# A change to a kernel

A Trainium2 kernel in raw Bass. Each change is traced through the code before it is run; then its result is given, and at the end why.

## The inputs

From the reference program:

~~~python
kernel_name = 'mk_gps_d1_gnn_r8_c30f04'
~~~

The reference program's inputs, by name, type and shape:

~~~text
x: float32 [1250, 512]
src: int32 [20000]
dst: int32 [20000]
L0_gnn_eps: float32 []
L0_gnn_W1: float32 [512, 1024]
L0_gnn_b1: float32 [1024]
L0_gnn_g1: float32 [1024]
L0_gnn_be1: float32 [1024]
L0_gnn_W2: float32 [1024, 512]
L0_gnn_b2: float32 [512]
L0_gnn_g2: float32 [512]
L0_gnn_be2: float32 [512]
L0_mix_Wq: float32 [512, 512]
L0_mix_bq: float32 [512]
L0_mix_Wk: float32 [512, 512]
L0_mix_bk: float32 [512]
L0_mix_Wv: float32 [512, 512]
L0_mix_bv: float32 [512]
L0_mix_Wp: float32 [512, 512]
L0_mix_bp: float32 [512]
L0_ffn_hash_proj: float32 [4, 512, 64]
L0_ffn_W1: float32 [64, 512, 256]
L0_ffn_W2: float32 [64, 256, 512]
~~~

## The kernel

This version passes the check below. Parts that the changes do not touch are left out, as marked.

~~~python
import concourse.bass as bass
from concourse import mybir
from contextlib import ExitStack
import math
F32 = mybir.dt.float32
I32 = mybir.dt.int32
U32 = mybir.dt.uint32
BF16 = mybir.dt.bfloat16
F16 = mybir.dt.float16
F32R = mybir.dt.float32r
ALU = mybir.AluOpType
ACT = mybir.ActivationFunctionType
AX = mybir.AxisListType
N = 1250
NT = 10
D = 512
HID = 1024
NE = 20000
ET = 157
WIN = 28
WMAX, KSLOT = 44, 960
OHG = 4
SPREAD = 15
BATCH = [(0, 1), (1, 3), (3, 6), (6, 10)]
NX, NY = 6, 4
CH = [(0, 418), (418, 416), (834, 416)]
NEXP = 64
CAP = 156
FILL = 10
def rows(i):
    return min(128, N - 128 * i)
def window(t, m):
    a, b = 128 * t, min(128 * (t + m), NE)
    sigma = math.sqrt(128 * m) * N * max(a + b, 256) / (NE * NE)
    return 2 * math.ceil((N * (b * b - a * a) / (NE * NE) + 2 + 6 * sigma) / 2)
def edge_groups():
    best, pick = [0.0] * (ET + 1), [None] * ET
    for t in reversed(range(ET)):
        for m in range(1, min(4, ET - t) + 1):
            w = window(t, m)
            work = m * (33 + w) + 2 * (16 + w) + (best[t + m])
            if w <= WMAX and 5 * m * w <= KSLOT // 2 and (pick[t] is None or work < best[t]):
                best[t], pick[t] = work, (t, m, w)
    out, t = [], 0
    while t < ET:
        out.append(pick[t])
        t += pick[t][1]
    return out
GRP = edge_groups()
NG = len(GRP)
def front_schedule():
    due = []
    def at(t, *step):
        due.append((t, len(due), step))
    begin, pair, unit, turn = 12.0, 6.0, 2.7, 1.5
    spent = 0
    at(11.2, "prep", 0)
    at(17.0, "prep", 1)
    work = [m * (33 + w) + 2 * (16 + w) for _, m, w in GRP]
    for g, w in enumerate(work):
        t = 13.6 + 96 * spent / sum(work)
        spent += w
        at(t - 2.3, "oh", g)
        at(t, "atm", g)
        at(t + 0.8, "ata", g)
    for i in range(NT):
        at(8.3 + 1.7 * i, "st", i)
    for q, (a, b) in enumerate(BATCH):
        at(8.3 + 1.7 * (b - 1) + 0.5, "sq", q)
        at(8.3 + 1.7 * (b - 1) + 0.9, "rr", q)
    for i in range(NT):
        k = begin + pair * i
        xt = k - (3.0 if i else 1.5)
        at(xt - 1.2, "xn", i)
# ... lines 75 to 132 left out
LATE = 3
GROUPS = [(0, 4), (4, 8), (8, NT)]
ARGMAX = [(0, 3), (3, 6), (6, 8), (8, NT)]
def route_order():
    order = [("lgp", i) for i in range(5)]
    for i in range(NT):
        order += [("lgp", i)] if i >= 5 else []
        order += [("lgt", i), ("lgc", i)]
        order += [("am", q) for q, (_, e) in enumerate(ARGMAX) if e == i + 1]
    for i in range(NT):
        order += [("rt", i), ("xac", i)]
    return order + [("pick",)]
def bank_plan(order):
    filled, plan = [0] * 8, {}
    def fill(key, *banks):
        for b in banks:
            filled[b] += 1
        plan[key] = [(b, filled[b]) for b in banks]
# ... lines 151 to 203 left out
def expert_order():
    order = [("tr", 0)]
    for r in range(32):
        order += [("tr", r + 1)] if r + 1 < 32 else []
        order.append(("up", r))
        order += [("down", r - 1)] if r >= 2 else []
        order.append(("hid", r))
        order += [("down", 0)] if r == 0 else []
    return order + [("down", 31)]
def eviction_order():
    order = expert_order()
    for r in range(32 - LATE, 31):
        order.remove(("down", r))
        order.insert(order.index(("hid", r + 1)) + 1, ("down", r))
    return order
def gnn_mix_moe(nc, x_in, edg_in, chk_in, wcol_in, low_in, w1g, w2g, wqkvp, hp_in, vec_in, brow_in, cst_in, we_in, out):
    xn_d = nc.dram_tensor("xn_rows", [N, D], F32, kind="Internal").ap()
    xx_d = nc.dram_tensor("xx_rows", [N, D], F32, kind="Internal").ap()
    y_d = nc.dram_tensor("y_rows", [2 * N, D], F32, kind="Internal").ap()
    with ExitStack() as ctx:
        def sb(name, shape, dt=F32):
            return ctx.enter_context(nc.sbuf_tensor(name, shape, dt))
        def sem(name):
            return ctx.enter_context(nc.semaphore("s_" + name))
        mm, transpose = nc.tensor.matmul, nc.tensor.transpose
        V, A, G = nc.vector, nc.scalar, nc.gpsimd
        SPLIT, END = 20240, 44204
        cuts = [0, 5000, 10000, SPLIT, 27896, 32896, 36992, END]
        with ExitStack() as names:
            ROUND = [names.enter_context(nc.sbuf_tensor(f"ROUND_{q}", [128, cuts[q + 1] - cuts[q]], F32R))
# ... lines 234 to 236 left out
        def big(first, size):
            return BIG1[:, first:first + size] if first < SPLIT else BIG2[:, first - SPLIT:first - SPLIT + size]
        def rounded(first, size):
            q = max(k for k in range(len(ROUND)) if cuts[k] <= first)
            return ROUND[q][:, first - cuts[q]:first - cuts[q] + size]
        def by(ap, k):
            return ap.rearrange("p (k n) -> p k n", k=k)
        XA = sb("XA", [128, NT, D])
        CST = sb("CST", [128, 743])
        VEC = sb("VEC", [128, 45])
        XG4 = sb("XG4", [128, D])
        KSUM = sb("KSUM", [128, D])
        KVB = sb("KVB", [128, 4, 128])
        KSB = sb("KSB", [128, 4, 128])
        KS32 = sb("KS32", [128, 4, 32])
        EDG = sb("EDG", [128, 2, ET], I32)
        LOROW = sb("LOROW", [1, NG], I32)
        FLAG = sb("FLAG", [1, 4])
        FLAGI = sb("FLAGI", [1, 4], I32)
        EST = sb("EST", [128, 4])
        DC = sb("DC", [128, 2])
        IC = sb("IC", [128, 2], I32)
        ST = sb("ST", [128, NT, 6])
        MV = sb("MV", [128, NT, 2])
        RR = sb("RR", [128, NT])
        NM = sb("NM", [128, NT])
        RP1 = sb("RP1", [128, NT])
        BST = sb("BST", [128, 2, 3, 6])
        BMV = sb("BMV", [128, 2, 8])
        NBQ = sb("NBQ", [128, 4])
        BQ1 = sb("BQ1", [128, 4])
        OPE = sb("OPE", [128, 1])
        EPS = sb("EPS", [128, 1])
        TRIB = sb("TRIB", [128, 128], BF16)
        ONEB = sb("ONEB", [128, 128], BF16)
        TIDX = sb("TIDX", [128, 32], I32)
        SCIDX = sb("SCIDX", [128, 32], I32)
        PS = ctx.enter_context(nc.psum_tensor("PS", [128, 8, 512], F32))
        IDN = CST[:, 0:128]
        TRI = CST[:, 128:256]
        IOTA = CST[:, 256:544]
        BD = CST[:, 544:672]
        VAL = CST[:, 672:682]
        AID = CST[:, 682:702]
        ONE = CST[:, 742:743]
# ... lines 282 to 285 left out
        XT, HTL, HTH = by(big(XT0, 5000), 4), by(rounded(XT0, 5000), 4), by(rounded(XT0 + 5000, 5000), 4)
        HTHf = HTH.bitcast(F32)
        XN, XNL, XNH = by(big(XN0, 5120), NT), by(rounded(XN0, 5120), NT), by(rounded(XN0 + 5120, 5120), NT)
        XNHf, XNLf = XNH.bitcast(F32), XNL.bitcast(F32)
        AT16 = by(big(AT0, 6250).bitcast(F16), NT)
        ATR = [rounded(AT0 + 6400 + 418 * s, 418) for s in range(3)]
        QT = by(big(QT0, 5000), 4)
        QZL, QZH = by(rounded(QT0, 5000), 4), by(rounded(RW0, 5000), 4)
        QZHf = QZH.bitcast(F32)
        GTS = by(big(KK0, 2048), 4)
        TMP = by(big(TM0, 2048), 4)
        WV = by(big(TM0, 2048), 4)
        WK, WQ = by(big(RW0, 2048), 4), by(big(RW0 + 2048, 2048), 4)
        PHI = [TMP[:, 0, :], TMP[:, 2, :], big(KK0, 512), big(KK0 + 512, 512)]
        BK, BP = big(BR0, 512), KSB[:, :, :].rearrange("p r e -> p (r e)")
        KEYOH = by(big(XT0 + 5000, OHG * KSLOT // 2).bitcast(F16), OHG)
        SRCOH = big(XT0 + 7240, OHG * 256).bitcast(F16).rearrange("p (g m w) -> p g m w", g=OHG, m=4)
        KEYF, SMF, NSM = (big(XT0 + 8264 + ET * q, ET) for q in range(3))
        IOTA16 = big(XT0 + 5000 + OHG * KSLOT // 2, NT * WMAX // 2).bitcast(F16)
        DIF = by(big(XT0 + 8884, 512).bitcast(F16), 8)
        WP = by(big(OH0, 2048), 4)
        CHK, WCOL = by(big(KK0, 2 * ET).bitcast(I32), 2), big(KK0 + 3 * ET, ET)
        SELB = big(XT0 + 9868, 128)
        KBI, REL, ORD = (big(XT0 + 9396 + ET * q, ET) for q in range(3))
        FRWi = big(KK0 + 2 * ET, ET)[0:1, :].bitcast(I32)
        ZR = [XG4[:, 0:418], KVB[:, :, :].rearrange("p r e -> p (r e)")[:, 0:418], XG4[:, 0:418]]
        ML, MH = by(rounded(AT0, 2048), 4), by(rounded(AT0 + 2048, 2048), 4)
# ... lines 313 to 318 left out
        H1, H1L = [big(a, N) for a in H1AT], [rounded(a, N) for a in H1AT]
        H1HAT = [AT0 + 4 * N, AT0 + 5 * N, BR0, BR0 + N, SPLIT - N, 10124, 10124 + N, 10124 + 2 * N]
        H1H = [rounded(a, N) for a in H1HAT]
        H1Hf = [a.bitcast(F32) for a in H1H]
        H2 = by(big(XT0, 5000), 4)
        HPX = by(big(XT0 + 5000, 1028), 4)
        HP = HPX[:, :, 0:256]
        ZERO = KVB[:, :, :].rearrange("p r e -> p (r e)")
        XNF = XN
        GXW = big(TM0, 512)
        OHW = big(TM0 + 512, 256)
        IOTAW = IOTA[:, 0:250]
        TM2 = by(big(41088, 2048), 4)
        RB = big(43136, 1024)
        RT = big(XT0, 4608)
        LG = big(41232, 2560).rearrange("p (a e) -> p a e", a=4 * NT)
        WIN1, WIN2 = (big(43792 + 160 * q, 160).rearrange("p (i a b) -> p i a b", i=NT, a=4) for q in range(2))
        IOTB, REV = big(44112, 32).bitcast(BF16), big(44144, 32).bitcast(BF16)
        AHL = big(44176, 20).bitcast(BF16)
        AHI, ALO = AHL[:, 0:20], AHL[:, 20:40]
        S1 = big(18316, 1924)
        off = [0]
        def scr(n):
            off[0] += n
            return S1[:, off[0] - n:off[0]]
        IOTAQ = scr(64).bitcast(F16)
        BEFORE = scr(16).rearrange("p (a b) -> p a b", a=4)
        SAME = scr(20)
        MX, IR, RANK = scr(40), scr(40), scr(40)
        PICK = scr(80).rearrange("p (i k h) -> p i k h", i=NT, k=2)
        REST = scr(20)
        SEL = scr(10).bitcast(BF16)
        SELI, ODDI = scr(20).bitcast(I32), scr(20).bitcast(I32)
        ODD, SIGN, BASE, PAIR = scr(20), scr(20), scr(20), scr(20)
        RAW, POSf, QS = scr(20), scr(20), scr(20)
        NM2, RSTD, VHX = scr(NT), scr(32), scr(32)
        BSX = scr(12).rearrange("p (j a) -> p j a", j=2)
        MVX = scr(4).rearrange("p (j a) -> p j a", j=2)
        SHX, NWT = scr(2).bitcast(I32), scr(2)
        FIRST = scr(1)
        QP = scr(10).bitcast(F16)
        OHS = scr(320).bitcast(BF16).rearrange("p (i e) -> p i e", i=NT)
        EQB = scr(768).bitcast(BF16).rearrange("p (a e) -> p a e", e=NEXP)
        OHE = RT[:, 0:640].bitcast(BF16).rearrange("p (i k e) -> p i k e", i=NT, k=2)
        PRD = RT[:, 640:1920].rearrange("p (i k e) -> p i k e", i=NT, k=2)
        LQ = RT[:, 1920:3200].bitcast(BF16).rearrange("p (a q) -> p a q", a=20)
        RP, RPH, RPL = (RT[:, 3200 + 320 * q:3520 + 320 * q].bitcast(BF16).rearrange("p (a r) -> p a r", a=20)
                        for q in range(3))
        VIDX = RT[:, 4200:4264].rearrange("p (a r) -> p a r", a=2)
        XG = [TM2[:, 0, :], TM2[:, 1, :], TM2[:, 2, :], XG4[:, :], big(4608, D), big(5120, D)]
        HG = S1[:, 900:1412].rearrange("p (s d) -> p s d", s=2)
        HT = TM2[:, 3, :].rearrange("p (s d) -> p s d", s=2)
        XTT = [a[:, :, :].rearrange("p r e -> p (r e)") for a in (KSB, KVB)]
        YS = [RB[:, 0:512], RB[:, 512:1024], KSUM[:, :], big(4096, D)]
        YL = big(20240, 10240).rearrange("p (i a d) -> p i a d", i=NT, a=2)
        HOT = by(rounded(KK0, 1250 * LATE), LATE)
        YHI, YLO = (by(rounded(36992 + 512 * LATE * q, 512 * LATE), LATE) for q in range(2))
        LTK, LTQ = big(36992 + 1024 * LATE, LATE), by(big(36992 + 1025 * LATE, 5 * LATE), LATE)
        yv = y_d.rearrange("(t a) d -> t a d", a=2)
        ring = [big(q, 2048) for q in [6028, 8076, 14220, 16268, *W2AT, 10124, 12172, *range(20240, 30481, 2048)]]
        ring += [XA[:, 4 * q:4 * q + 4, :].rearrange("p i d -> p (i d)") for q in range(2)]
        ring += [big(0, 2048), big(2048, 2048)]
        NR = len(ring)
        NPR = NR // 2
        HALVED = [NPR, 31]
        def slot(e):
            return e if e < NR else slot(2 * ((e - NR) // 2) + (e - NR) % 2)
        order = front_schedule()
        plan = bank_plan(order)
        ro = expert_order()
        def at_of(key):
            return plan[key][0]
        full = [sem(f"full{b}") for b in range(8)]
        moved = [sem(f"moved{b}") for b in range(8)]
        sd_row = [sem(f"d_row{i}") for i in range(NT)]
        sd_edg, sd_cst, sd_vec, sd_brow, sd_w1, sd_hp, sd_yz, sd_out = (
            sem("d_" + n) for n in ("edg", "cst", "vec", "brow", "w1", "hp", "yz", "out"))
        sd_w2 = [sem(f"d_w2{q}") for q in range(2)]
        sd_w = {n: sem("d_w" + n) for n in "kvqp"}
        sd_we = [sem(f"d_we{q}") for q in range(NPR)]
        sd_half, sd_xal = sem("d_half"), sem("d_xal")
        sd_xx = [sem(f"d_xx{g}") for g in range(len(GROUPS))]
        sd_xg = [sem(f"d_xg{q}") for q in range(NX)]
        sd_ys = [sem(f"d_ys{q}") for q in range(NY)]
        (s_pool, s_key, s_dif, s_oh, s_soa, s_sod, s_koh, s_st, s_sq, s_rr, s_xn, s_xh, s_xl, s_res0, s_kr, s_ke,
         s_phi, s_ksum, s_g, s_ope, s_qr, s_qe, s_q, s_atr, s_agg, s_hth, s_htl, s_qz, s_qzl,
         s_kvt, s_mh) = (
            sem(n) for n in ("pool", "key", "dif", "oh", "soa", "sod", "koh", "st", "sq", "rr", "xn", "xh", "xl", "res0",
                             "kr", "ke", "phi", "ksum", "g", "ope", "qr", "qe", "q", "atr",
                             "agg", "hth", "htl", "qz", "qzl", "kvt", "mh"))
        s_hot, s_xz = sem("hot"), sem("xz")
        (s_link, s_w1h, s_w1s, s_w2s, s_nv, s_ns, s_nb, s_relu, s_h1h, s_h1s, s_xst, s_rstd, s_nm, s_sel, s_par, s_lgz, s_ohs, s_lq,
         s_tidx, s_res, s_most) = (
            sem(n) for n in ("link", "w1h", "w1s", "w2s", "nv", "ns", "nb", "relu", "h1h", "h1s", "xst", "rstd", "nm", "sel",
                             "par", "lgz", "ohs", "lq", "tidx", "res", "most"))
        fu = {n: sem("fu_" + n) for n in
              ("load", "idx", "w", "row", "xt", "xc", "up", "gelu", "down", "yc", "sc", "xg", "ys", "hid", "dve", "tab", "end", "nrm", "fin", "drop", "dy")}
        ra = {n: sem("ra_" + n) for n in ("one", "sum", "end", "x", "t", "u", "s")}
        ra.update({n: fu[n] for n in ("idx", "row", "dve")})
        M2 = CAP - 64
        EX = big(20240, 2048)
# ... lines 420 to 425 left out
        XRAW = big(26660, D)[0:M2, :]
        DROP, DIDX = big(27172, 20), big(27192, 20).bitcast(I32)
        IT, IS = big(26640, 1)[0:M2, :].bitcast(I32), big(26641, 1)[0:M2, :].bitcast(I32)
        DSTC, SRCC = EDG[:, 1, :], EDG[:, 0, :]
        NKEY = {"key": 1, "bad": 2, "flag": 3}
        TILES = [0] + [t + m for t, m, _ in GRP]
        SRC_ON_ACT = [g % 3 != 0 for g in range(NG)]
        def stored(sems, last, n):
            return [(sems[q % n], 16 * (q // n + 1)) for q in range(max(0, last - n + 1), last + 1)]
        LAST = [(31 - LATE - q) // NY + 1 for q in range(NY)]
        def conv_free(j):
            if j % NT == NT - 1:
                b, use = plan["agg", j // NT][3]
                return full[b], use
            return s_agg, (j // NT) * (NT - 1) + j % NT + 1
        def end_of_experts(eng):
            b, use = at_of(("down", 31))
            eng.wait_ge(full[b], use)
            for sm, value in stored(sd_ys, 31 - LATE, NY):
                eng.wait_ge(sm, value)
        def tensor(pe):
            def products(o, ah, al, bh, bl, first, last):
                mm(o, ah, bh, start=first, stop=False)
                mm(o, ah, bl, start=False, stop=False)
                return mm(o, al, bh, start=False, stop=last)
            def bank(key):
                b, use = at_of(key)
                if use > 1:
                    pe.wait_ge(moved[b], use - 1)
                return b, use
# ... lines 456 to 612 left out
            def rows_of_x(f):
                pe.wait_ge(s_res0, NT)
                for g, (a, e) in enumerate(GROUPS):
                    b, use = bank(("xat", f, g))
                    for i in range(a, e):
                        ins = transpose(PS[:, b, 128 * (i - a):128 * (i - a) + rows(i)], XA[0:rows(i), i, 128 * f:128 * f + 128],
                                        IDN[0:rows(i), 0:rows(i)])
                    ins.then_inc(full[b], 1)
            for t in range(4):
# ... lines 622 to 638 left out
                if t == 1:
# ... lines 640 to 642 left out
                    for k in range(4):
                        ins = mm(PS[:, b, 0:256], XG4[:, 0:128], HP[:, k, :], start=(k == 0), stop=(k == 3))
                    ins.then_inc(full[b], 1)
            rows_of_x(3)
# ... lines 647 to 696 left out
            for step in ro:
# ... lines 698 to 700 left out
                if kind == "tr":
                    pe.wait_ge(sd_xg[r % NX], 16 * (r // NX + 1))
                    for k in range(4):
                        ins = transpose(PS[:, b, 128 * k:128 * k + 128], XG[r % NX][:, 128 * k:128 * k + 128], IDN)
                elif kind == "up":
                    bt, ut = at_of(("tr", r))
# ... lines 707 to 737 left out
            for i in range(NT + 1):
                for j, ts in ((i, range(LATE - 1)), (i - 1, range(LATE - 1, LATE))):
                    if 0 <= j < NT:
                        n, (b, use) = rows(j), at_of(("fin", j))
                        for t in ts:
# ... lines 743 to 746 left out
                            if j == 0:
                                pe.wait_ge(s_hot, t + 1)
                                bd, ud = at_of(("down", 32 - LATE + t))
                                pe.wait_ge(moved[bd], ud)
                            mm(PS[0:n, b, :], HOT[:, t, 128 * j:128 * j + n], YHI[:, t, :], start=(t == 0), stop=False)
                            ins = mm(PS[0:n, b, :], HOT[:, t, 128 * j:128 * j + n], YLO[:, t, :], start=False,
                                     stop=(t == LATE - 1))
                        if j < i:
                            ins.then_inc(full[b], 1)
        def vector(dve):
            done = [0]
            def link(ins):
                done[0] += 1
                ins.then_inc(s_link, 1)
                dve.wait_ge(s_link, done[0])
# ... lines 762 to 766 left out
            for step in order:
# ... lines 768 to 796 left out
                elif kind == "st":
                    i, n = step[1], rows(step[1])
                    dve.wait_ge(sd_row[i], 16)
                    link(V.bn_stats(ST[0:n, i, :], XA[0:n, i, :]))
                    V.bn_aggr(MV[0:n, i, :], ST[0:n, i, :]).then_inc(s_st, 1)
                elif kind == "rr":
# ... lines 803 to 936 left out
                elif kind == "pa":
                    i, n, (b, use) = step[1], rows(step[1]), at_of(("p", step[1]))
                    dve.wait_ge(full[b], use)
                    V.scalar_tensor_tensor(XA[0:n, i, :], XA[0:n, i, :], RP1[0:n, i:i + 1], PS[0:n, b, :], ALU.mult,
                                           ALU.add).then_inc(moved[b], 1)
                elif kind == "w1l":
# ... lines 943 to 945 left out
            def residual(i):
                n, (b, use) = rows(i), at_of(("p", i))
                dve.wait_ge(moved[b], use)
                V.scalar_tensor_tensor(XA[0:n, i, :], XA[0:n, i, :], NM[0:n, i:i + 1], BP[0:n, :], ALU.add,
                                       ALU.add).then_inc(s_res0, 1)
            def norm(t, s, m, key, buf, gam, bet):
# ... lines 952 to 981 left out
            def add_x(f):
                for g, (a, e) in enumerate(GROUPS):
                    o, w = 128 * a, min(128 * e, N) - 128 * a
                    b, use = at_of(("xat", f, g))
                    dve.wait_ge(full[b], use)
                    dve.wait_ge(s_relu, 9 + f if f < 3 else 12 + g)
                    V.tensor_tensor(H2[:, f, o:o + w], H2[:, f, o:o + w], PS[:, b, 0:w], ALU.add).then_inc(moved[b], 1)
# ... lines 989 to 1080 left out
            dve.wait_ge(moved[b], use)
            V.tensor_scalar(TIDX[:, :], SCIDX[:, :], 1, None, ALU.arith_shift_right).then_inc(s_tidx, 1)
            b, use = at_of("most")
            dve.wait_ge(full[b], use)
# ... lines 1085 to 1087 left out
            def spread(p):
                for j in range(2):
                    r = 2 * p + j
                    dve.wait_ge(sd_xg[r % NX], 16 * (r // NX + 1))
                    V.bn_stats(BSX[:, j, :], XG[r % NX]).then_inc(s_xst, 1)
                    dve.wait_ge(s_xst, r + 1)
                    ins = V.bn_aggr(MVX[:, j, :], BSX[:, j, :])
                link(ins)
                link(V.tensor_scalar(VHX[:, 2 * p:2 * p + 2], MVX[:, :, 1], 1e-5, 0.5, ALU.add, ALU.mult))
            def root(p):
                v, y = VHX[:, 2 * p:2 * p + 2], RSTD[:, 2 * p:2 * p + 2]
                link(V.tensor_scalar(SHX, v.bitcast(I32), 1, None, ALU.arith_shift_right))
                link(V.tensor_scalar(y.bitcast(I32), SHX, -1.0, float(0x5f3759df - 2 ** 22 - 2 ** 31), ALU.mult, ALU.add))
                for q in range(3):
                    link(V.tensor_tensor(NWT, y, y, ALU.mult))
                    link(V.tensor_tensor(NWT, NWT, v, ALU.mult))
                    ins = V.scalar_tensor_tensor(y, NWT, 1.5, y, ALU.subtract, ALU.mult)
                    if q < 2:
                        link(ins)
                ins.then_inc(s_rstd, 1)
            spread(0)
            root(0)
            for step in eviction_order():
                kind, r, (b, use) = step[0], step[1], at_of(step)
                if kind == "hid":
                    dve.wait_ge(full[b], use)
                    if r >= 2:
                        bd, ud = at_of(("down", r - 2))
                        dve.wait_ge(full[bd], ud)
                    V.tensor_copy(HT[:, r % 2, :], PS[:, b, 0:256]).then_inc(moved[b], 1)
                    if r == 0:
                        spread(1)
                    if r % 2 == 0 and r // 2 + 1 < 16:
                        root(r // 2 + 1)
                    elif r % 2 == 1 and r // 2 + 2 < 16:
                        spread(r // 2 + 2)
                elif kind == "down":
                    dve.wait_ge(full[b], use)
                    t = r - (32 - LATE)
                    if r >= NY:
                        dve.wait_ge(sd_ys[r % NY], 16 * min(r // NY, LAST[r % NY]))
                    if t >= 0:
                        link(V.tensor_tensor(YS[r % NY], PS[:, b, :], XG[r % NX], ALU.add))
                        link(V.tensor_scalar(YHI[:, t, :], YS[r % NY], 0.5, None, ALU.mult))
                        V.scalar_tensor_tensor(YLO[:, t, :], YS[r % NY], 0.5, YHI.bitcast(F32)[:, t, :], ALU.mult,
                                               ALU.subtract).then_inc(moved[b], 1)
                    else:
                        V.tensor_tensor(YS[r % NY], PS[:, b, :], XG[r % NX], ALU.add).then_inc(moved[b], 1)
                    if r == 31 - 2 * LATE:
                        link(V.tensor_copy(LTK, TIDX[:, 32 - LATE:32]))
                        link(V.scalar_tensor_tensor(LTQ, IOTA[:, 0:5].unsqueeze(1).broadcast_to([128, LATE, 5]), -250.0,
                                                    LTK.unsqueeze(2).broadcast_to([128, LATE, 5]), ALU.mult, ALU.add))
                    if 32 - 2 * LATE <= r < 32 - LATE:
                        t = r - (32 - 2 * LATE)
                        V.tensor_tensor(HOT[:, t, :].rearrange("p (q w) -> p q w", q=5),
                                        IOTA[:, 0:250].unsqueeze(1).broadcast_to([128, 5, 250]),
                                        LTQ[:, t, :].unsqueeze(2).broadcast_to([128, 5, 250]), ALU.is_equal).then_inc(s_hot, 1)
            dve.wait_ge(s_res, 1)
            most = dve.value_load(FLAGI[0:1, 1:2], min_val=0, max_val=2 * N)
            with dve.If(most >= 64):
                end_of_experts(dve)
                full_dve(dve)
            dve.wait_ge(s_nm, NT)
            link(V.tensor_scalar(NM2, NM[:, :], -2.0, None, ALU.mult))
            for i in range(NT + 1):
                if i < NT:
                    n = rows(i)
                    dve.wait_ge(sd_row[i], 32)
                    done[0] += 1
                    V.scalar_tensor_tensor(YL[0:n, i, 0, :], YL[0:n, i, 0, :], NM2[0:n, i:i + 1], YL[0:n, i, 1, :], ALU.add,
                                           ALU.add).then_inc(s_link, 1)
                if i > 0:
                    n, (b, use) = rows(i - 1), at_of(("fin", i - 1))
                    y = YL[0:n, i - 1, 0, :]
                    dve.wait_ge(full[b], use)
                    dve.wait_ge(s_link, done[0] - (1 if i < NT else 0))
                    V.scalar_tensor_tensor(y, y, 0.5, PS[0:n, b, :], ALU.mult, ALU.add).then_inc(s_res, 1)
        def scalar(act):
            act.dma_start(CST[:, :], cst_in[:, 0:743]).then_inc(sd_cst, 16)
            act.dma_start(WK, wqkvp[0].rearrange("(k p) n -> p k n", p=128)).then_inc(sd_w["k"], 16)
            act.dma_start(VEC[:, :], vec_in[:, :]).then_inc(sd_vec, 16)
            act.dma_start(BK, brow_in[:, 0:512]).then_inc(sd_brow, 16)
            act.dma_start(BP, brow_in[:, 512:1024]).then_inc(sd_brow, 16)
            act.dma_start(SELB, cst_in[:, 743:871]).then_inc(sd_brow, 16)
            act.dma_start(WQ, wqkvp[2].rearrange("(k p) n -> p k n", p=128)).then_inc(sd_w["q"], 16)
            act.dma_start(WP, wqkvp[3].rearrange("(k p) n -> p k n", p=128)).then_inc(sd_w["p"], 16)
            for step in order:
                kind = step[0]
                if kind == "sq":
                    q = slice(*BATCH[step[1]])
                    act.wait_ge(s_st, BATCH[step[1]][1])
                    if step[1] == 0:
                        act.wait_ge(s_pool, 2)
                    A.activation(RR[:, q], MV[:, q, 1], ACT.Sqrt, bias=EPS[:, 0:1]).then_inc(s_sq, 1)
                elif kind == "xn":
                    i, n = step[1], rows(step[1])
                    act.wait_ge(s_rr, 1 + sum(i >= b for _, b in BATCH[:-1]))
                    A.activation(XN[0:n, i, :], XA[0:n, i, :], ACT.Identity, bias=NM[0:n, i:i + 1],
                                 scale=RR[0:n, i:i + 1]).then_inc(s_xn, 1)
                elif kind == "xtc":
                    i, n, (b, use) = step[1], rows(step[1]), at_of(("xt", step[1]))
                    act.wait_ge(full[b], use)
                    pv = PS[:, b, :].rearrange("p (k n) -> p k n", k=4)[:, :, 0:n]
# ... lines 1191 to 1272 left out
            def norm(t, m, buf):
                act.wait_ge(s_nv, t + 1)
                A.activation(m[:, 3:4], m[:, 2:3], ACT.Sqrt).then_inc(s_ns, 1)
                act.wait_ge(s_nb, t + 1)
                for a, e in GROUPS if t == 11 else [(0, NT)]:
                    part = buf[:, 128 * a:min(128 * e, N)]
                    A.activation(part, part, ACT.Relu, bias=m[:, 7:8], scale=m[:, 5:6]).then_inc(s_relu, 1)
# ... lines 1280 to 1298 left out
            for step in route_order():
# ... lines 1300 to 1307 left out
                elif kind == "xac":
                    i, n, (b, use) = step[1], rows(step[1]), at_of(("rt", step[1]))
                    act.wait_ge(full[b], use)
                    act.wait_ge(s_nm, NT)
                    A.activation(XA[0:n, i, :], PS[0:n, b, :], ACT.Identity, bias=NM[0:n, i:i + 1]).then_inc(moved[b], 1)
                    act.wait_ge(moved[b], use)
                    act.dma_start(xx_d[128 * i:128 * i + n, :], XA[0:n, i, :]).then_inc(sd_xx[i // 4], 16)
            A.activation(FIRST, EPS[:, 0:1], ACT.Gelu)
            for step in ro:
# ... lines 1317 to 1344 left out
        def gpsimd(pool):
# ... lines 1346 to 1348 left out
            G.memset(ONEB[:, :], 1.0).then_inc(s_pool, 1)
            G.memset(KVB[:, 0, :], 1.0).then_inc(s_pool, 1)
            for step in order:
                kind = step[0]
                if kind == "phi":
                    i, n = step[1], rows(step[1])
                    u = PHI[i % 4][0:n, :]
                    pool.wait_ge(s_phi, i + 1)
                    if i == 0:
                        G.tensor_copy(KSUM[:, :], u).then_inc(s_ksum, 1)
                    else:
                        pool.wait_ge(s_ksum, i)
                        G.tensor_tensor(KSUM[0:n, :], KSUM[0:n, :], u, ALU.add).then_inc(s_ksum, 1)
                elif kind == "wide":
                    pool.wait_ge(s_key, NKEY["flag"])
                    far = pool.value_load(FLAGI[0:1, 0:1], min_val=0, max_val=2000)
                    with pool.If(far >= WIN):
                        wide_pool(pool)
            b, use = at_of(("m", 3))
            pool.wait_ge(full[b], use)
            G.memset(ZERO, 0.0).then_inc(s_pool, 1)
            G.memset(XG4[:, 128:512], 0.0)
            G.memset(XG4[:, 0:128], 1.0 / D).then_inc(s_pool, 1)
            b, use = at_of(("h1", 7, 2))
            pool.wait_ge(full[b], use)
            G.memset(HPX[:, :, 256:257], -1.0 / D).then_inc(s_pool, 1)
            def gather_pair(r):
                G.indirect_dma_start(out=XG[r % NX], out_offset=None, in_=xx_d[:, :],
                                     in_offset=bass.IndirectOffsetOnAxis(ap=TIDX[:, r:r + 1], axis=0),
                                     bounds_check=N - 1, oob_is_err=False).then_inc(sd_xg[r % NX], 16)
            def scatter_pair(r):
                b, use = at_of(("down", r))
                pool.wait_ge(moved[b], use)
                G.indirect_dma_start(out=y_d[:, :], out_offset=bass.IndirectOffsetOnAxis(ap=SCIDX[:, r:r + 1], axis=0),
                                     in_=YS[r % NY], in_offset=None, bounds_check=2 * N - 1,
                                     oob_is_err=False).then_inc(sd_ys[r % NY], 16)
            step = [0]
            def chain(ins):
                step[0] += 1
                ins.then_inc(s_par, 1)
                pool.wait_ge(s_par, step[0])
            pool.wait_ge(s_sel, 4)
            chain(G.tensor_copy(ODD, ODDI))
            chain(G.tensor_scalar(SIGN, ODD, -2.0, 1.0, ALU.mult, ALU.add))
            chain(G.tensor_tensor(BASE, SAME, SIGN, ALU.mult))
            chain(G.tensor_tensor(BASE, BASE, ODD, ALU.subtract))
            pool.wait_ge(s_sel, 5)
            chain(G.tensor_tensor(RPH, RP, AHI.unsqueeze(2).broadcast_to([128, 20, 32]), ALU.mult))
            chain(G.tensor_tensor(RPL, RP, ALO.unsqueeze(2).broadcast_to([128, 20, 32]), ALU.mult))
            pool.wait_ge(s_tidx, 1)
            for g, (i, e) in enumerate(GROUPS):
                pool.wait_ge(sd_xx[g], 16 * (e - i))
            b, use = at_of("slots")
            pool.wait_ge(full[b], use)
            for r in range(NX):
                gather_pair(r)
            b, use = at_of("slots")
            pool.wait_ge(moved[b], use)
            pool.wait_ge(sd_yz, 16 * 20)
            for r in range(32):
                if r + NX < 32:
                    b, use = at_of(("down", r))
                    pool.wait_ge(moved[b], use)
                    late = r + NX - (32 - LATE)
                    if late >= 0:
                        G.memset(XG[r % NX], 0.0).then_inc(s_xz, 1)
                        pool.wait_ge(s_xz, late + 1)
                    gather_pair(r + NX)
                if r != 1 and r - 1 <= 31 - LATE:
                    scatter_pair(max(r - 1, 0))
            pool.wait_ge(s_res, 1)
            most = pool.value_load(FLAGI[0:1, 1:2], min_val=0, max_val=2 * N)
            with pool.If(most >= 64):
                end_of_experts(pool)
                full_pool(pool)
        def sync(sp):
            def load_expert(e):
                sp.dma_start(ring[slot(e)], we_in[e]).then_inc(sd_we[e // 2 % NPR], 16)
            def load_half(e, h):
                sp.dma_start(ring[slot(e)][:, 1024 * h:1024 * h + 1024],
                             we_in[e][:, 1024 * h:1024 * h + 1024]).then_inc(sd_we[e // 2 % NPR] if h else sd_half, 16)
            sp.dma_start(EDG[:, :, :], edg_in.rearrange("p (a t) -> p a t", a=2)).then_inc(sd_edg, 16)
            sp.dma_start(WCOL, wcol_in[:, :]).then_inc(sd_edg, 16)
            sp.dma_start(CHK[:, 0:2, :], chk_in.rearrange("p (a t) -> p a t", a=2)).then_inc(sd_edg, 16)
            for i in range(NT):
                n = rows(i)
                sp.dma_start(XA[0:n, i, :], x_in[128 * i:128 * i + n, :]).then_inc(sd_row[i], 16)
                if i == 2:
                    sp.dma_start(LOROW[:, :], low_in[:, 0:NG]).then_inc(sd_edg, 16)
                    sp.dma_start(FRWi, low_in[:, NG:NG + ET]).then_inc(sd_edg, 16)
            sp.wait_ge(s_q, 12)
            sp.dma_start(WV, wqkvp[1].rearrange("(k p) n -> p k n", p=128)).then_inc(sd_w["v"], 16)
            sp.wait_ge(s_key, NKEY["flag"])
            for b, use in plan["agg", 2]:
                sp.wait_ge(full[b], use)
            far = sp.value_load(FLAGI[0:1, 0:1], min_val=0, max_val=2000)
            with sp.If(far >= WIN):
                wide_sp(sp)
            sp.dma_start(big(XN0, 4096), w1g[:, :]).then_inc(sd_w1, 16)
            b, use = at_of(("kvt",))
            sp.wait_ge(full[b], use)
            for t in range(4):
                if t == 2:
                    b, use = at_of(("p", NT - 1))
                    sp.wait_ge(full[b], use)
                sp.dma_start(W2[t], w2g.rearrange("(k p) (t n) -> t p k n", p=128, t=4)[t]).then_inc(sd_w2[t // 2], 16)
            sp.wait_ge(s_pool, 5)
            for i in range(20):
                n = min(128, 2 * N - 128 * i)
                sp.dma_start(y_d[128 * i:128 * i + n, :], ZERO[0:n, :]).then_inc(sd_yz, 16)
            b, use = at_of(("h1", 7, 2))
            sp.wait_ge(full[b], use)
            sp.dma_start(HP, hp_in.rearrange("(k p) n -> p k n", p=128)).then_inc(sd_hp, 16)
            for e in range(4):
                load_expert(e)
            for t in range(4):
# ... lines 1465 to 1492 left out
            with sp.If(most >= 64):
                end_of_experts(sp)
                full_sp(sp)
            for sm, value in stored(sd_ys, 31 - LATE, NY):
                sp.wait_ge(sm, value)
            for i in range(NT):
# ... lines 1499 to 1502 left out
            def link(ins):
                n[0] += 1
                ins.then_inc(ra["dve"], 1)
                eng.wait_ge(ra["dve"], n[0])
# ... lines 1507 to 1533 left out
        def wide_sp(eng):
            for i in range(NT):
                m = rows(i)
                eng.wait_ge(ra["x"], i + 1)
                eng.dma_start(xn_d[128 * i:128 * i + m, :], XNF[0:m, i, :]).then_inc(ra["s"], 16)
            eng.wait_ge(ra["s"], 16 * NT)
            eng.wait_ge(ra["end"], 1)
        def wide_pool(eng):
            eng.wait_ge(ra["s"], 16 * NT)
            with eng.Fori(0, ET):
                eng.wait_ge(ra["idx"], 1)
                eng.sem_clear(ra["idx"])
                G.indirect_dma_start(out=GXW, out_offset=None, in_=xn_d[:, :],
                                     in_offset=bass.IndirectOffsetOnAxis(ap=IC[:, 0:1], axis=0)).then_inc(fu["xg"], 16)
                eng.drain().then_inc(ra["row"], 1)
# ... lines 1549 to 1570 left out
        def take(eng, name, value):
            eng.wait_ge(fu[name], value)
            eng.sem_clear(fu[name])
        def full_dve(eng):
            n = [0]
            def link(ins):
                n[0] += 1
                ins.then_inc(fu["dve"], 1)
                eng.wait_ge(fu["dve"], n[0])
            link(V.tensor_scalar(DROP, POSf, CAP - 0.5, 8192.0, ALU.is_lt, ALU.mult))
            V.scalar_tensor_tensor(DIDX, AID, -1.0, DROP, ALU.add, ALU.add).then_inc(fu["drop"], 1)
            link(V.tensor_scalar(QS, POSf, -64.0, None, ALU.add))
            link(V.tensor_tensor(L2, IOTA[:, 0:M2].unsqueeze(1).broadcast_to([128, 20, M2]),
                                 QS.unsqueeze(2).broadcast_to([128, 20, M2]), ALU.is_equal))
            link(V.tensor_tensor(R2F, IOTA[:, 0:NEXP].unsqueeze(1).broadcast_to([128, 20, NEXP]),
                                 SEL.unsqueeze(2).broadcast_to([128, 20, NEXP]), ALU.is_equal))
            link(V.tensor_tensor(R2F, R2F, AID.unsqueeze(2).broadcast_to([128, 20, NEXP]), ALU.mult))
            V.memset(DC[:, 0:1], 0.0).then_inc(fu["tab"], 1)
            take(eng, "up", 1)
            link(V.tensor_copy(V2, PS[0:M2, 0, 0:NEXP]))
            link(V.tensor_scalar(V3, V2, 1.0, -1.0, ALU.max, ALU.add))
            link(V.tensor_copy(T2, V3))
            link(V.tensor_scalar(T2, T2, 1, None, ALU.arith_shift_right))
            link(V.tensor_scalar(V3, V2, 0.5, 8192.0, ALU.is_lt, ALU.mult))
            link(V.scalar_tensor_tensor(V3, V2, -1.0, V3, ALU.add, ALU.add))
            link(V.tensor_copy(S2, V3))
            eng.sem_clear(fu["dve"])
            with eng.Fori(0, NEXP) as e:
                n[0] = 0
                link(V.tensor_copy(IT, T2[:, bass.ds(e, 1)]))
                link(V.tensor_copy(IS, S2[:, bass.ds(e, 1)]))
                eng.sem_clear(fu["dve"])
                V.memset(DC[:, 0:1], 0.0).then_inc(fu["load"], 1)
                V.memset(DC[:, 1:2], 0.0).then_inc(fu["idx"], 1)
                take(eng, "row", 1)
                n[0] = 0
                link(V.bn_stats(BSX[0:M2, 0, :], XG[0][0:M2, :]))
                link(V.bn_aggr(MVX[0:M2, 0, :], BSX[0:M2, 0, :]))
                v, y, sh, t = VHX[0:M2, 0:1], RSTD[0:M2, 0:1], SHX[0:M2, 0:1], NWT[0:M2, 0:1]
                link(V.tensor_scalar(v, MVX[0:M2, 0, 1:2], 1e-5, 0.5, ALU.add, ALU.mult))
                link(V.tensor_scalar(sh, v.bitcast(I32), 1, None, ALU.arith_shift_right))
                link(V.tensor_scalar(y.bitcast(I32), sh, -1.0, float(0x5f3759df - 2 ** 22 - 2 ** 31), ALU.mult, ALU.add))
                for q in range(3):
                    link(V.tensor_tensor(t, y, y, ALU.mult))
                    link(V.tensor_tensor(t, t, v, ALU.mult))
                    link(V.scalar_tensor_tensor(y, t, 1.5, y, ALU.subtract, ALU.mult))
                link(V.tensor_copy(XRAW, XG[0][0:M2, :]))
                eng.sem_clear(fu["dve"])
                V.tensor_scalar(XG[0][0:M2, :], XG[0][0:M2, :], y, None, ALU.mult).then_inc(fu["nrm"], 1)
                take(eng, "xt", 1)
                V.tensor_copy(XTT[0][:, :].rearrange("p (k n) -> p k n", k=4)[:, :, 0:M2],
                              PS[:, 0, :].rearrange("p (k n) -> p k n", k=4)[:, :, 0:M2]).then_inc(fu["xc"], 1)
                take(eng, "down", 1)
                V.tensor_tensor(YS[0][0:M2, :], PS[0:M2, 4, :], XRAW, ALU.add).then_inc(fu["yc"], 1)
                take(eng, "sc", 1)
            V.memset(DC[:, 0:1], 0.0).then_inc(fu["fin"], 1)
            V.memset(DC[:, 1:2], 0.0).then_inc(fu["end"], 1)
        def full_pool(eng):
            eng.wait_ge(fu["drop"], 1)
            eng.wait_ge(sd_xal, 32)
            for q in range(20):
                n = rows(q // 2)
                G.indirect_dma_start(out=y_d[:, :], out_offset=bass.IndirectOffsetOnAxis(ap=DIDX[0:n, q:q + 1], axis=0),
                                     in_=XA[0:n, q // 2, :], in_offset=None, bounds_check=2 * N - 1,
                                     oob_is_err=False).then_inc(fu["dy"], 16)
            with eng.Fori(0, NEXP):
                take(eng, "idx", 1)
                G.indirect_dma_start(out=XG[0][0:M2, :], out_offset=None, in_=xx_d[:, :],
                                     in_offset=bass.IndirectOffsetOnAxis(ap=IT, axis=0)).then_inc(fu["xg"], 16)
                eng.drain().then_inc(fu["row"], 1)
                take(eng, "yc", 1)
                G.indirect_dma_start(out=y_d[:, :], out_offset=bass.IndirectOffsetOnAxis(ap=IS, axis=0),
                                     in_=YS[0][0:M2, :], in_offset=None, bounds_check=2 * N - 1,
                                     oob_is_err=False).then_inc(fu["ys"], 16)
                eng.drain().then_inc(fu["sc"], 1)
        def full_sp(eng):
            for q in range(2):
                eng.dma_start(XA[:, 4 * q:4 * q + 4, :],
                              xx_d[512 * q:512 * q + 512, :].rearrange("(i p) d -> p i d", p=128)).then_inc(sd_xal, 16)
            with eng.Fori(0, NEXP) as e:
                take(eng, "load", 1)
                eng.dma_start(EX[:, :], we_in[bass.ds(e, 1), :, :].rearrange("a p n -> (a p) n")).then_inc(fu["w"], 16)
            take(eng, "end", 1)
            eng.wait_ge(fu["dy"], 16 * 20)
        def full_act(eng):
            with eng.Fori(0, NEXP):
                take(eng, "gelu", 1)
                A.activation(HT[:, 0, 0:2 * M2], PS[:, 2, 0:2 * M2], ACT.Gelu).then_inc(fu["hid"], 1)
        def full_pe(eng):
            take(eng, "tab", 1)
            for j in range(20):
                last = mm(PS[0:M2, 0, 0:NEXP], L2[:, j, :], R2F[:, j, :], start=(j == 0), stop=(j == 19))
            last.then_inc(fu["up"], 1)
            with eng.Fori(0, NEXP):
                take(eng, "nrm", 1)
                for k in range(4):
                    last = nc.tensor.transpose(PS[:, 0, 128 * k:128 * k + M2], XG[0][0:M2, 128 * k:128 * k + 128],
                                               IDN[0:M2, 0:M2])
                last.then_inc(fu["xt"], 1)
                take(eng, "xc", 1)
                take(eng, "w", 16)
                for f2 in range(2):
                    for k in range(4):
                        last = mm(PS[:, 2, M2 * f2:M2 * f2 + M2], EX[:, 256 * k + 128 * f2:256 * k + 128 * f2 + 128],
                                  XTT[0][:, 128 * k:128 * k + M2], start=(k == 0), stop=(k == 3))
                last.then_inc(fu["gelu"], 1)
                take(eng, "hid", 1)
                for f2 in range(2):
                    last = mm(PS[0:M2, 4, :], HT[:, 0, M2 * f2:M2 * f2 + M2],
                              EX[:, 1024 + 512 * f2:1024 + 512 * f2 + 512], start=(f2 == 0), stop=(f2 == 1))
                last.then_inc(fu["down"], 1)
            eng.wait_ge(fu["fin"], 1)
        block = ctx.enter_context(nc.Block())
        block.sync(lambda eng: sync(eng))
        block.gpsimd(lambda eng: gpsimd(eng))
        block.scalar(lambda eng: scalar(eng))
        block.vector(lambda eng: vector(eng))
        block.tensor(lambda eng: tensor(eng))
def constants(np):
    c = np.zeros((128, 871), np.float32)
    p = np.arange(128)
    c[:, 0:128] = np.eye(128)
    c[:, 128:256] = p[:, None] < p[None, :]
    c[:, 256:544] = np.arange(288)[None, :]
    c[:, 544:672] = (p[:, None] // 64) == (p[None, :] // 64)
    c[:, 742] = 1
    c[:, 743:871] = p[:, None] % 32 == 16 * (p[None, :] // 64)
    for i in range(NT):
        c[:, 672 + i] = 64 - 1000 * ((128 * i + p) >= N)
# ... lines 1700 to 1705 left out
def kernel(**inputs):
# ... lines 1707 to 1711 left out
    def tiles(a):
        return a.reshape(ET, 128).T
# ... lines 1714 to 1725 left out
    def cols(a):
        return a.reshape(-1, 128).T
# ... lines 1728 to 1745 left out
    for name, a in arrays.items():
        a = np.ascontiguousarray(a)
        ins[f"in_{name}"] = a
        args.append(nc.dram_tensor(f"in_{name}", a.shape, _mybir.dt.from_np(a.dtype), kind="ExternalInput").ap())
    out = nc.dram_tensor("out_0", (N, D), _mybir.dt.float32, kind="ExternalOutput").ap()
# ... lines 1751 to 1754 left out
~~~

## The check

Each version is built for the chip and then run in the instruction-level simulator with its race detector on. The run must end, and the outputs must be finite and agree with the reference within bounds. A version can fail by a data race, a semaphore race, a deadlock, NaN or inf, wrong values, a read of memory that it has not written, or a refusal by the build. The simulator fills memory that was never written with NaN and refuses most reads of bytes that still belong to an earlier tile.

## Change 1, to the kernel above

~~~diff
--- before.py
+++ after.py
@@ -22,7 +22,7 @@
 OHG = 4
 SPREAD = 15
 BATCH = [(0, 1), (1, 3), (3, 6), (6, 10)]
-NX, NY = 6, 4
+NX, NY = 8, 4
 CH = [(0, 418), (418, 416), (834, 416)]
 NEXP = 64
 CAP = 156
@@ -365,7 +365,7 @@
         RP, RPH, RPL = (RT[:, 3200 + 320 * q:3520 + 320 * q].bitcast(BF16).rearrange("p (a r) -> p a r", a=20)
                         for q in range(3))
         VIDX = RT[:, 4200:4264].rearrange("p (a r) -> p a r", a=2)
-        XG = [TM2[:, 0, :], TM2[:, 1, :], TM2[:, 2, :], XG4[:, :], big(4608, D), big(5120, D)]
+        XG = [TM2[:, 0, :], TM2[:, 1, :], TM2[:, 2, :], XG4[:, :], big(4608, D), big(5120, D), XA[:, 8, :], XA[:, 9, :]]
         HG = S1[:, 900:1412].rearrange("p (s d) -> p s d", s=2)
         HT = TM2[:, 3, :].rearrange("p (s d) -> p s d", s=2)
         XTT = [a[:, :, :].rearrange("p r e -> p (r e)") for a in (KSB, KVB)]
@@ -1137,8 +1137,8 @@
                         link(V.tensor_copy(LTK, TIDX[:, 32 - LATE:32]))
                         link(V.scalar_tensor_tensor(LTQ, IOTA[:, 0:5].unsqueeze(1).broadcast_to([128, LATE, 5]), -250.0,
                                                     LTK.unsqueeze(2).broadcast_to([128, LATE, 5]), ALU.mult, ALU.add))
-                    if 32 - 2 * LATE <= r < 32 - LATE:
-                        t = r - (32 - 2 * LATE)
+                    if 33 - 2 * LATE <= r < 33 - LATE:
+                        t = r - (33 - 2 * LATE)
                         V.tensor_tensor(HOT[:, t, :].rearrange("p (q w) -> p q w", q=5),
                                         IOTA[:, 0:250].unsqueeze(1).broadcast_to([128, 5, 250]),
                                         LTQ[:, t, :].unsqueeze(2).broadcast_to([128, 5, 250]), ALU.is_equal).then_inc(s_hot, 1)
@@ -1627,7 +1627,7 @@
             V.memset(DC[:, 1:2], 0.0).then_inc(fu["end"], 1)
         def full_pool(eng):
             eng.wait_ge(fu["drop"], 1)
-            eng.wait_ge(sd_xal, 32)
+            eng.wait_ge(sd_xal, 64)
             for q in range(20):
                 n = rows(q // 2)
                 G.indirect_dma_start(out=y_d[:, :], out_offset=bass.IndirectOffsetOnAxis(ap=DIDX[0:n, q:q + 1], axis=0),
@@ -1647,6 +1647,8 @@
             for q in range(2):
                 eng.dma_start(XA[:, 4 * q:4 * q + 4, :],
                               xx_d[512 * q:512 * q + 512, :].rearrange("(i p) d -> p i d", p=128)).then_inc(sd_xal, 16)
+                eng.dma_start(XA[0:rows(8 + q), 8 + q, :],
+                              xx_d[1024 + 128 * q:1024 + 128 * q + rows(8 + q), :]).then_inc(sd_xal, 16)
             with eng.Fori(0, NEXP) as e:
                 take(eng, "load", 1)
                 eng.dma_start(EX[:, :], we_in[bass.ds(e, 1), :, :].rearrange("a p n -> (a p) n")).then_inc(fu["w"], 16)
~~~

### Trace

1. Hunks in order.
 - `NX, NY = 8, 4`: `sd_xg` grows to eight semaphores, and `r % NX`, `r // NX` and `r + NX` change in gathers, transposes, statistics and evictions.
 - `XG` gains `XA[:, 8, :]` and `XA[:, 9, :]`.
 - The HOT window moves from r = 26..28 to r = 27..29, still t = 0..2, with `s_hot`.
 - `wait_ge(sd_xal, 64)` replaces 32.
 - `full_sp` gains two loads of XA tiles 8 and 9, each adding 16 to `sd_xal`.

2. Gather rotation. The prologue issues r = 0..7 on `sd_xg[0..7]`. In the loop, r = 0 waits on `moved` of down 0 and gathers tile 8 into slot 0. r = 12 gathers tile 20 into slot 4. r = 23 gathers tile 31 into slot 7. Readers wait on `16 * (r // NX + 1)`: 16 for tile 7, 32 for tile 8, 64 for tile 31. Each slot has one gather in flight, since the next waits for the down eviction of the last. That eviction follows the down product, hence the transpose of the same tile. Closed.

3. Can `spread` starve? At hid 1 it needs tiles 6 and 7, both in the prologue. At hid 27 it needs tiles 30 and 31, gathered after downs 22 and 23, which are evicted earlier. No cycle. Late memsets: `late = r + NX - 29` gives 0, 1, 2 at r = 21, 22, 23, and `s_xz` reaches 1, 2, 3 in step. Closed.

4. Do earlier accesses to XA tiles 8 and 9 conflict with the new gathers? `xac` writes `XA[0:n, i, :]`, waits on `moved[b]`, then stores to `xx_d` with `sd_xx[i // 4]`. Pool waits `16 * (e - i)` for every group; group 2 gives 32, both stores complete. The Trainium skill's DMA page says the full count means the data has landed, so the source was read. The ring uses `XA[:, 4 * q:4 * q + 4, :]` for q = 0, 1, tiles 0..7 only, so weights do not overlap these slots.

5. HOT window. `s_hot` still receives three increments, and PE waits `t + 1`. LTQ is written at `r == 31 - 2 * LATE` = 25, before r = 27. Down 29 comes after hid 30 in `eviction_order`, so its HOT build simply follows that eviction; no earlier PE work waits on `s_hot` in printed lines. Closed.

6. Overflow path. `full_sp` now issues four loads, 4 x 16 = 64, which matches the new wait. `rows(8)` = 128 and `rows(9)` = 1250 - 1152 = 98, so the slices are 1024:1152 and 1152:1250, in bounds. `end_of_experts(sp)` precedes them. Closed.

7. Who writes all 128 partitions of the new slots before the first read? Slot 6 is tile 8 with 128 rows, all loaded by `sp.dma_start(XA[0:n, i, :], ...)`. Slot 7 is tile 9 with n = 98. The load, `pa`, `residual` and `xac` all write `[0:n]`, so partitions 98..127 of `XA[:, 9, :]` have no writer in printed lines.

8. Does the gather of tile 7 write these 30 partitions? Tile r holds two experts, 64 slots each: partitions 64..127 belong to the second. The load is 2 * 1250 / 64, about 39 per expert, and overflow is handled only when `most >= 64`. Partition 98 is slot 34 and partition 127 is slot 63. With fewer than 64 tokens in expert 15, at least partition 127 is an empty slot.

9. Could empty slots carry a valid index? `TIDX` is `SCIDX >> 1`, and the same SCIDX drives the scatter with `bounds_check=2 * N - 1, oob_is_err=False`. A valid empty index would scatter junk into a real row of `y_d`. The table's making is left out, but `full_dve` shows the pattern, adding 8192 where the entry is empty. The `G.memset(XG[r % NX], 0.0)` before late gathers also fits rows that a gather skips. So the gather leaves partition 127, and probably about 103..127, as they were.

10. Does that matter? `V.bn_stats(BSX[:, j, :], XG[r % NX])` reads all 128 partitions of tile 7, as does `transpose(..., XG[r % NX][:, 128 * k:...], IDN)`. No zeroing precedes tile 7, since `late` is non-negative only from tile 29. The old slot 3, XG4, is fully written by two memsets, and tile 7 formerly reused slot 1. Three opening lines of `gpsimd` are left out; no printed line suggests they fill this tail, and the printed users of XA tile 9 take only `rows(9)`.

11. Weighing. Rotation, stores, HOT and overflow counts close. The tail of XA tile 9 is read on every schedule when tile 7 is first measured or transposed, holding bytes never written, NaN in the simulator. The forecast is a failure by that uninitialised read; its NaN symptom is the nearest alternative description.

Verdict before the run: it reads memory that it has not written, or goes out of bounds (chance of passing: 10 in 100).

### Result

The version produced NaN or inf.

~~~text
NonfiniteError: XA has 11776 nan elements, 17.96875%
~~~

## Trying a fix

Steps 7 to 10 found it: 11776 is 23 rows of 512, and 17.96875% is 23 of 128 partitions of `XA[:, 9, :]`, likely 105..127. The slot needs zeros before gather 7. Separately, `full_sp` can overwrite slots 6 and 7 before evictions 30 and 31 read them.

~~~diff
--- before.py
+++ after.py
@@ -1401,4 +1401,5 @@
             b, use = at_of("slots")
             pool.wait_ge(full[b], use)
+            chain(G.memset(XG[7], 0.0))
             for r in range(NX):
                 gather_pair(r)
@@ -1645,4 +1646,6 @@
                 eng.drain().then_inc(fu["sc"], 1)
         def full_sp(eng):
+            b, use = at_of(("down", 31))
+            eng.wait_ge(moved[b], use)
             for q in range(2):
                 eng.dma_start(XA[:, 4 * q:4 * q + 4, :],
~~~

The memset follows both group 2 stores, and `chain` finishes it before gather 7, so skipped rows hold zeros. It adds a seventh, ordered increment to `s_par`, harmless to any earlier count. The wait in `full_sp` rests on the last eviction, which no overflow step holds back. The remaining risk is a hazard on XA tiles 8 and 9 in left-out lines, or a fault the NaN hid; the repair looks likelier to pass. Chance of passing: 84 in 100.

The patched version passed the check.

The pass confirms that zeros below gather 7 remove the NaN; the patched version was not run on a chip. It cures that fault, though gathers 0 to 6 also queue behind the memset, which covers 128 partitions where 98 to 127 lacked a writer. The `full_sp` wait matches the printed order, but no run tested it alone, and whether the overflow branch ran is not shown, so that hunk is not proven.

## Why change 1 failed

The simulator fills memory that was never written with NaN, and a gather with `oob_is_err=False` does not write the rows that it skips; the first comes from the stated check, the second is borne out by the run, which found 23 rows of NaN. Before the change tile 7 reused slot 1, slot 3 was `XG4`, filled by two memsets, and XA was no gather slot.

The other hazard, that `full_sp` overwrites slots 6 and 7 too early, was shown by the code, not by a run: `full` of down 31 counts the product, while `moved` counts the eviction that reads `XG[r % NX]`. `end_of_experts` waits only for the first and for the scatters up to tile 28. Before the change `full_sp` loaded XA tiles 0 to 7, which the eviction does not read.

On a chip those rows hold leftover bytes. Their results would likely be dropped by the scatter bounds, so harm is unclear; not run.

The trace in hindsight. Steps 7 to 10 decided it. Step 3 is false in "At hid 1 it needs tiles 6 and 7". At r = 1 the call is `spread(r // 2 + 2)` = `spread(2)`, tiles 4 and 5; tiles 6 and 7 come at hid 3. Its conclusion stands, as all four are in the prologue. Step 6 closed too early: it counted the loads and noted `end_of_experts(sp)`, but did not ask whether that call waits for the last evictions. In the printed lines it does not.

Steps 8 and 9 inferred the slot layout and the out-of-range index from other printed lines, since the lines that make the table are left out, and step 10 said openly that three opening lines of `gpsimd` were unseen. The verdict named a read of unwritten memory, while the check reported NaN, which step 11 had given as the nearest alternative; the cause is the same. The guess of step 9, about 103 to 127, was two partitions wider than the result. The new slots, the `HOT` window and the `sd_xal` count also stand in the patched version.

To carry over. When a gather that skips out-of-range rows is given a buffer, new or reused, compare the partitions its earlier writers cover, the short last tile included, with the partitions its readers take.
